# A change to a kernel

A Trainium2 kernel in Tile for eight cores. Each change is traced through the code before it is run; then its result is given, and at the end why.

## The inputs

From the reference program:

~~~python
kernel_name = 'mk_xattn_ffn_d1_seqx_r8_f20e63'
~~~

The reference program's inputs, by name, type and shape, before any split over the cores:

~~~text
x: bfloat16 [16, 128, 256]
fside_S2_0: bfloat16 [128]
ctx_2048: bfloat16 [16, 128, 256]
L0_xattn_k: bfloat16 [16, 256]
L0_ffn_w_gate: bfloat16 [256, 8]
L0_ffn_w1: bfloat16 [8, 256, 512]
L0_ffn_w3: bfloat16 [8, 256, 512]
L0_ffn_w2: bfloat16 [8, 512, 256]
~~~

## The kernel

This version passes the check below.

~~~python
import numpy as np
import ml_dtypes
from concourse import mybir
import concourse.bass as bass
from concourse.libnrt import PhysicalAddress, logical_to_physical_core_id
from concourse.kernels.custom_comms.operand import get_peer_info
F32 = mybir.dt.float32
BF = mybir.dt.bfloat16
ALU = mybir.AluOpType
AF = mybir.ActivationFunctionType
CORES = ("core_a", "core_b", "hbm")
EPS = 1e-5
C = 64
def input_shard_spec():
    return {
        "x": (None, CORES, None),
        "ctx_2048": (None, CORES, None),
        "fside_S2_0": (CORES,),
        "L0_xattn_k": (CORES, None),
    }
def phys_of(arm, q):
    lg = arm.logical - arm.logical % 8 + q
    return PhysicalAddress.from_phys(logical_to_physical_core_id(lg, arm.node_id_4), node_id=arm.node_id_4)
def const_table():
    t = np.zeros((128, 128 * 4 + 64 + 8), np.float32)
    p = np.arange(128)[:, None]
    m = np.arange(128)[None, :]
    t[:, 0:128] = p == m
    t[:, 128:256] = p + m == 127
    t[:, 256:384] = (p % 16) == (m % 16)
    t[:, 384:512] = p <= m
    t[:, 512:576] = np.arange(1, 65)[None, :]
    t[:, 576:584] = -2e-7 * np.arange(8)[None, :]
    return t.astype(ml_dtypes.bfloat16)
def kernel(tc, ins, outs):
    nc = tc.nc
    x, ctx, kk, bias = ins["x"], ins["ctx_2048"], ins["L0_xattn_k"], ins["fside_S2_0"]
    wg, w1, w3, w2 = ins["L0_ffn_w_gate"], ins["L0_ffn_w1"], ins["L0_ffn_w3"], ins["L0_ffn_w2"]
    out = outs[0]
    V = nc.vector
    ctab = nc.inline_tensor(const_table())
    zero = nc.inline_tensor(np.zeros((2, 128), ml_dtypes.bfloat16))
    with (
        tc.sbuf_pool(name="const", bufs=1) as cp,
        tc.sbuf_pool(name="work", bufs=2) as wp,
        tc.tile_pool(name="dr", bufs=1, space=bass.MemoryType.DRAM) as dp,
        tc.psum_pool(name="pbig", bufs=4) as pbig,
        tc.psum_pool(name="pt", bufs=2) as pt,
        tc.psum_pool(name="pacc", bufs=1) as pacc,
    ):
        pad = dp.tile([2, 384], BF, name="pad")
        ct = cp.tile([128, 584], BF, name="ct")
        sk = cp.tile([128, 2], BF, name="sk")
        wgs = cp.tile([128, 2, 8], BF, name="wgs")
        nc.scalar.dma_start(out=pad[:, 128:384], in_=kk[:, :])
        nc.gpsimd.dma_start(out=pad[:, 0:128], in_=zero[:, :])
        nc.gpsimd.dma_start(out=ct[:, 256:584], in_=ctab[:, 256:584])
        nc.gpsimd.dma_start(out=wgs[:], in_=wg[:, :].rearrange("(k p) e -> p k e", p=128))
        for h in range(2):
            nc.gpsimd.dma_start(out=sk[:, h:h + 1], in_=bias[h * 8:h * 8 + 8].unsqueeze(1).unsqueeze(2).to_broadcast([8, 16, 1]))
        warm = cp.tile([128, 512], BF, name="warm")
        V.memset(warm[:].bitcast(mybir.dt.uint32), 0)
        epsb = cp.tile([128, 1], F32, name="epsb")
        V.memset(epsb[:], EPS)
        ones = cp.tile([128, 128], BF, name="ones")
        V.memset(ones[:], 1.0 / 256)
        rcv = [cp.tile([128, 8, 256], BF, name="rcv%d" % h) for h in range(2)]
        nc.gpsimd.memset(rcv[0][:].bitcast(mybir.dt.uint32), 0)
        nc.gpsimd.memset(rcv[1][:].bitcast(mybir.dt.uint32), 0)
        with tc.collective(replica_groups=[list(range(8))], shared_outs=[rcv[0][:], rcv[1][:]], sems=2) as cc, tc.manual_schedule():
            body(tc, nc, cp, wp, dp, pbig, pt, pacc, rcv, cc, ctab, pad, ct, sk, wgs, warm, epsb, ones,
                 x, ctx, w1, w3, w2, out)
def body(tc, nc, cp, wp, dp, pbig, pt, pacc, rcv, cc, ctab, pad, ct, sk, wgs, warm, epsb, ones, x, ctx, w1, w3, w2, out):
    V, S, T, G, D = nc.vector, nc.scalar, nc.tensor, nc.gpsimd, nc.sync
    xs = [cp.tile([128, 256], BF, name="xs%d" % h) for h in range(2)]
    cs = [cp.tile([128, 256], BF, name="cs%d" % h) for h in range(2)]
    gt = [cp.tile([128, 256], BF, name="gt%d" % h) for h in range(2)]
    gn = [cp.tile([128, 256], BF, name="gn%d" % h) for h in range(2)]
    w1s = [cp.tile([128, 2, 2, 512], BF, name="w1s%d" % q) for q in range(4)]
    w3s = [cp.tile([128, 2, 2, 512], BF, name="w3s%d" % q) for q in range(4)]
    w2s = [cp.tile([128, 2, 4, 256], BF, name="w2s%d" % q) for q in range(4)]
    def rows(t, h):
        return t[:, h * 8:(h + 1) * 8, :].rearrange("b i l -> i b l")
    def load_w(q):
        D.dma_start(out=w1s[q][:], in_=w1[2 * q:2 * q + 2].rearrange("e (k p) i -> p e k i", p=128))
        D.dma_start(out=w3s[q][:], in_=w3[2 * q:2 * q + 2].rearrange("e (k p) i -> p e k i", p=128))
        D.dma_start(out=w2s[q][:], in_=w2[2 * q:2 * q + 2].rearrange("e (k p) i -> p e k i", p=128))
    D.dma_start(out=xs[0][:], in_=rows(x, 0))
    D.dma_start(out=ct[:, 0:256], in_=ctab[:, 0:256])
    D.dma_start(out=cs[0][:], in_=rows(ctx, 0))
    D.dma_start(out=xs[1][:], in_=rows(x, 1))
    D.dma_start(out=cs[1][:], in_=rows(ctx, 1))
    for h in range(2):
        p0 = pad[:]
        D.dma_start(out=gt[h][:], in_=bass.AP(p0.tensor, p0.offset + h * 384 + 1, [[1, 128], [1, 256]]))
    for q in range(4):
        load_w(q)
    S.preload_act_table_set("natural_log_exp_and_others")
    ident = ct[:, 0:128]
    flipm = ct[:, 128:256]
    bmask = ct[:, 256:384]
    tri = ct[:, 384:512]
    iota1 = ct[:, 512:576]
    tie = ct[:, 576:584]
    skf = cp.tile([128, 2], F32, name="skf")
    mh = [cp.tile([128, 128], BF, name="mh%d" % h) for h in range(2)]
    acc = [pacc.tile([128, 512], F32, name="acc%d" % h) for h in range(2)]
    res = [cp.tile([128, 256], F32, name="res%d" % h) for h in range(2)]
    xn = [cp.tile([128, 256], BF, name="xn%d" % h) for h in range(2)]
    P = [[cp.tile([128, 2, C], BF, name="P%d%d" % (h, q)) for q in range(4)] for h in range(2)]
    PTs = [cp.tile([128, 4, 128], BF, name="PTs%d" % h) for h in range(2)]
    wgh = cp.tile([128, 2, 2, 8], BF, name="wgh")
    z = [dict(), dict()]
    def warmup(n):
        wt = pt.tile([128, 512], F32, name="wt", tag="t")
        for i in range(n):
            T.matmul(wt[:], warm[:, 0:128], warm[:], start=True, stop=True)
    def newton(E, mv, name):
        ve = wp.tile([128, 1], F32, name="ve" + name)
        nv = wp.tile([128, 1], F32, name="nv" + name)
        y = wp.tile([128, 1], F32, name="yr" + name)
        a = wp.tile([128, 1], F32, name="ar" + name)
        I32 = mybir.dt.int32
        E.tensor_scalar(out=ve[:], in0=mv[:, 1:2], scalar1=EPS, scalar2=None, op0=ALU.add)
        E.tensor_scalar(out=nv[:], in0=mv[:, 1:2], scalar1=EPS, scalar2=-0.5, op0=ALU.add, op1=ALU.mult)
        E.tensor_scalar(out=y[:].bitcast(I32), in0=ve[:].bitcast(I32), scalar1=-0.5, scalar2=float(0x5F3759DF), op0=ALU.mult, op1=ALU.add)
        for _ in range(3):
            if E is G:
                G.tensor_tensor(out=a[:], in0=y[:], in1=y[:], op=ALU.mult)
                G.tensor_scalar(out=a[:], in0=a[:], scalar1=nv[:, 0:1], scalar2=1.5, op0=ALU.mult, op1=ALU.add)
                G.tensor_tensor(out=y[:], in0=a[:], in1=y[:], op=ALU.mult)
                continue
            E.scalar_tensor_tensor(out=a[:], in0=y[:], scalar=nv[:, 0:1], in1=y[:], op0=ALU.mult, op1=ALU.mult)
            E.scalar_tensor_tensor(out=y[:], in0=a[:], scalar=1.5, in1=y[:], op0=ALU.add, op1=ALU.mult)
        return y
    def ln_stats(h):
        st = wp.tile([128, 6], F32, name="st")
        mv = wp.tile([128, 2], F32, name="mv")
        V.bn_stats(st[:], xs[h][:])
        V.bn_aggr(mv[:], st[:])
        if h == 0:
            rs = wp.tile([128, 1], F32, name="rs")
            S.activation(rs[:], mv[:, 1:2], AF.Ln, bias=epsb[:])
            S.activation(rs[:], rs[:], AF.Exp, scale=-0.5)
        else:
            rs = newton(G, mv, "g")
        z[h].update(mv=mv, rs=rs)
    def ln_apply(h):
        v = cp.tile([128, 256], BF, name="v%d" % h)
        V.tensor_scalar(out=v[:], in0=xs[h][:], scalar1=z[h]["mv"][:, 0:1], scalar2=z[h]["rs"][:, 0:1], op0=ALU.subtract, op1=ALU.mult)
        z[h]["v"] = v
    def trans(h, src, name, evac):
        tp = pt.tile([128, 2, 128], BF, name="tp", tag="t")
        for s in range(2):
            T.transpose(tp[:, s, :], src[:, s * 128:(s + 1) * 128], ident)
        o = cp.tile([128, 2, 128], BF, name="%s%d" % (name, h))
        evac(o[:], tp[:])
        z[h][name] = o
    def toeplitz(h, evac):
        gp = pt.tile([128, 256], F32, name="gp", tag="t")
        T.matmul(gp[:], flipm, gt[h][:], start=True, stop=True)
        evac(gn[h][:], gp[:])
    def gate_prep():
        gm = pt.tile([128, 8], F32, name="gm", tag="t")
        for s in range(2):
            T.matmul(gm[:], ones[:], wgs[:, s, :], start=s == 0, stop=s == 1)
        wf = wp.tile([128, 2, 8], F32, name="wf")
        V.tensor_tensor(out=wf[:], in0=wgs[:], in1=gm[:].unsqueeze(1).to_broadcast([128, 2, 8]), op=ALU.subtract)
        V.tensor_scalar(out=wf[:], in0=wf[:], scalar1=1.0 / 30.0, scalar2=None, op0=ALU.mult)
        G.tensor_copy(wgh[:, 0], wf[:])
        G.tensor_tensor(out=wgh[:, 1], in0=wf[:], in1=wgh[:, 0], op=ALU.subtract)
    def kvm(h, s):
        kv = cp.tile([128, 8, 8, 16], BF, name="kv%d%d" % (h, s))
        V.tensor_tensor(
            out=kv[:],
            in0=z[h]["vT"][:, s, :].rearrange("p (i b) -> p i b", i=8).unsqueeze(2).to_broadcast([128, 8, 8, 16]),
            in1=z[h]["cT"][:, s, :].rearrange("p (j b) -> p j b", j=8).unsqueeze(1).to_broadcast([128, 8, 8, 16]),
            op=ALU.mult)
        z[h]["kv%d" % s] = kv
    def vxm(h):
        vx = wp.tile([128, 256], BF, name="vx")
        V.tensor_tensor(out=vx[:], in0=z[h]["v"][:], in1=cs[h][:], op=ALU.mult)
        z[h]["vx"] = vx
    def upm(h):
        up = pt.tile([128, 256], F32, name="up", tag="t")
        T.matmul(up[:], mh[h][:], z[h]["vx"][:], start=True, stop=True)
        z[h]["up"] = up
    def pum(h):
        pu = wp.tile([128, 256], BF, name="pu")
        V.tensor_tensor(out=pu[:], in0=z[h]["up"][:], in1=cs[h][:], op=ALU.mult)
        z[h]["pu"] = pu
    def resid(h):
        T.matmul(acc[h][:, 0:256], ident, xs[h][:], start=True, stop=False)
    def skipsum(h):
        T.matmul(acc[h][:, 0:256], ident, z[h]["pu"][:], start=False, stop=False)
    def conv(h, s, c):
        y = pbig.tile([128, 4, 8, 16], F32, name="y", tag="big")
        def sl(t):
            return z[h]["kv%d" % t][:, 4 * c:4 * c + 4].rearrange("p i j b -> p (i j b)")
        yo = y[:].rearrange("p i j b -> p (i j b)")
        if s == 0:
            T.matmul(yo, gn[h][:, 0:128], sl(0), start=True, stop=True)
        else:
            T.matmul(yo, gn[h][:, 128:256], sl(0), start=True, stop=False)
            T.matmul(yo, gn[h][:, 0:128], sl(1), start=False, stop=True)
        z[h]["y%d%d" % (s, c)] = y
    def ycopy(h, s, c):
        yb = wp.tile([128, 4, 8, 16], BF, name="yb", bufs=4)
        S.copy(yb[:], z[h]["y%d%d" % (s, c)][:])
        z[h]["y%d%d" % (s, c)] = yb
    def prod(h, s, c):
        src = z[h]["y%d%d" % (s, c)]
        pr = wp.tile([128, 4, 8, 16], BF, name="pr", bufs=4)
        V.tensor_tensor(
            out=pr[:], in0=src[:],
            in1=z[h]["cT"][:, s, c * 64:(c + 1) * 64].rearrange("p (i b) -> p i b", i=4).unsqueeze(2).to_broadcast([128, 4, 8, 16]),
            op=ALU.mult)
        z[h]["pr%d%d" % (s, c)] = pr
    def isum(h, s, c, last=False):
        pr = z[h]["pr%d%d" % (s, c)]
        for i in range(4):
            T.matmul(acc[h][:, s * 128:(s + 1) * 128], pr[:, i].rearrange("p j b -> p (j b)"), ident, start=False, stop=last and i == 3)
    def r_stats(h):
        sb = wp.tile([128, 256], BF, name="sb")
        S.copy(sb[:], acc[h][:, 0:256])
        st = wp.tile([128, 6], F32, name="st2")
        mv = wp.tile([128, 2], F32, name="mv2")
        V.bn_stats(st[:], acc[h][:, 0:256])
        V.bn_aggr(mv[:], st[:])
        z[h].update(sb=sb, mv2=mv)
    def r_trans(h):
        trans(h, z[h]["sb"], "sT", S.copy)
    def r_rstd(h):
        z[h]["rs2"] = newton(V, z[h]["mv2"], "v")
    def r_logits(h):
        lg = pt.tile([128, 8], F32, name="lg", tag="t")
        for s in range(2):
            for u in range(2):
                T.matmul(lg[:], z[h]["sT"][:, s, :], wgh[:, u, s, :], start=s == 0 and u == 0, stop=s == 1 and u == 1)
        nr = wp.tile([128, 8], F32, name="nr")
        V.scalar_tensor_tensor(out=nr[:], in0=lg[:], scalar=z[h]["rs2"][:, 0:1], in1=tie, op0=ALU.mult, op1=ALU.add)
        z[h]["nr"] = nr
    def r_tanh(h):
        t = wp.tile([128, 8], F32, name="t")
        S.activation(t[:], z[h]["nr"][:], AF.Tanh)
        z[h]["t"] = t
    def r_xn(h):
        V.tensor_scalar(out=xn[h][:], in0=acc[h][:, 0:256], scalar1=z[h]["mv2"][:, 0:1], scalar2=z[h]["rs2"][:, 0:1], op0=ALU.subtract, op1=ALU.mult)
    def r_top(h):
        nr = z[h]["nr"]
        m8 = wp.tile([128, 8], F32, name="m8")
        V.max(m8[:], nr[:])
        mask = wp.tile([128, 8], BF, name="mask")
        V.tensor_scalar(out=mask[:], in0=nr[:], scalar1=m8[:, 1:2], scalar2=None, op0=ALU.is_ge)
        r_xn(h)
        cum = pt.tile([128, 8], F32, name="cum", tag="t")
        T.matmul(cum[:], tri, mask[:], start=True, stop=True)
        key = wp.tile([128, 8], BF, name="key")
        V.tensor_tensor(out=key[:], in0=cum[:], in1=mask[:], op=ALU.mult)
        z[h].update(m8=m8, key=key)
    def r_P(h, q):
        V.tensor_tensor(
            out=P[h][q][:],
            in0=iota1.unsqueeze(1).to_broadcast([128, 2, C]),
            in1=z[h]["key"][:, 2 * q:2 * q + 2].unsqueeze(2).to_broadcast([128, 2, C]),
            op=ALU.is_equal)
    def r_w(h):
        t = z[h]["t"]
        tm = wp.tile([128, 8], F32, name="tm")
        V.max(tm[:], t[:])
        d = wp.tile([128, 8], F32, name="d")
        V.tensor_scalar(out=d[:], in0=t[:], scalar1=tm[:, 0:1], scalar2=None, op0=ALU.subtract)
        th = wp.tile([128, 8], F32, name="th")
        S.activation(th[:], d[:], AF.Tanh, scale=15.0)
        den = wp.tile([128, 8], F32, name="den")
        V.tensor_scalar(out=den[:], in0=th[:], scalar1=-1.0, scalar2=1.0, op0=ALU.mult, op1=ALU.add)
        V.reciprocal(den[:], den[:])
        ed = wp.tile([128, 8], F32, name="ed")
        ssum = wp.tile([128, 1], F32, name="ssum")
        V.scalar_tensor_tensor(out=ed[:], in0=th[:], scalar=1.0, in1=den[:], op0=ALU.add, op1=ALU.mult, accum_out=ssum[:])
        V.reciprocal(ssum[:], ssum[:])
        w = wp.tile([128, 8], BF, name="w")
        V.tensor_scalar(out=w[:], in0=ed[:], scalar1=ssum[:, 0:1], scalar2=None, op0=ALU.mult)
        PW = [wp.tile([128, 2, C], BF, name="PW%d" % q) for q in range(4)]
        for q in range(4):
            G.tensor_tensor(out=PW[q][:], in0=P[h][q][:], in1=w[:, 2 * q:2 * q + 2].unsqueeze(2).to_broadcast([128, 2, C]), op=ALU.mult)
        z[h]["PW"] = PW
    def r_PT(h):
        ptp = pt.tile([128, 4, 128], BF, name="ptp", tag="t")
        for q in range(4):
            T.transpose(ptp[:, q, :], z[h]["PW"][q][:].rearrange("p e c -> p (e c)"), ident)
        S.copy(PTs[h][:], ptp[:])
    U = [(0, 0), (1, 0), (2, 0), (0, 1), (1, 1), (3, 0), (2, 1), (3, 1)]
    f = {}
    def gather(k):
        if k >= len(U):
            return
        q, h = U[k]
        xgp = pt.tile([128, 2, 128], F32, name="xgp", tag="t")
        for s in range(2):
            T.matmul(xgp[:, s, :], xn[h][:, s * 128:(s + 1) * 128], P[h][q][:].rearrange("p e c -> p (e c)"), start=True, stop=True)
        xg = wp.tile([128, 2, 128], BF, name="xg", bufs=3)
        S.copy(xg[:], xgp[:])
        f[k, "xg"] = xg
    def hid(k):
        if k >= len(U):
            return
        q, h = U[k]
        xg = f[k, "xg"]
        h1 = pbig.tile([128, 2, 4, C], F32, name="h1", tag="big")
        h3 = pbig.tile([128, 2, 4, C], F32, name="h3", tag="big")
        for hp, ws in ((h1, w1s[q]), (h3, w3s[q])):
            for e in range(2):
                for ib in range(4):
                    for s in range(2):
                        T.matmul(hp[:, e, ib, :], ws[:, e, s, ib * 128:(ib + 1) * 128], xg[:, s, e * C:(e + 1) * C], start=s == 0, stop=s == 1)
        sg = wp.tile([128, 2, 4, C], BF, name="sg")
        S.activation(sg[:], h1[:], AF.Silu)
        f[k, "h3"], f[k, "sg"] = h3, sg
    def gate(k):
        h3, sg = f[k, "h3"], f[k, "sg"]
        hh = wp.tile([128, 2, 4, C], BF, name="hh")
        V.tensor_tensor(out=hh[:], in0=h3[:], in1=sg[:], op=ALU.mult)
        f[k, "hh"] = hh
    def down(k):
        q, h = U[k]
        gate(k)
        hh = f[k, "hh"]
        yp = pt.tile([128, 256], F32, name="yp", tag="t")
        for ib in range(4):
            for e in range(2):
                T.matmul(yp[e * C:(e + 1) * C, :], hh[:, e, ib, :], w2s[q][:, e, ib, :], start=ib == 0, stop=ib == 3)
        ys = wp.tile([128, 256], BF, name="ys")
        V.tensor_copy(ys[:], yp[:])
        f[k, "ys"] = ys
    def scatter(k):
        if k < 0:
            return
        q, h = U[k]
        n = [u[1] for u in U[:k]].count(h)
        T.matmul(acc[h][:, 256:512], PTs[h][:, q, :], f[k, "ys"][:], start=n == 0, stop=n == 3)
        if n == 3:
            V.tensor_tensor(out=rcv[h][:, 0, :], in0=acc[h][:, 256:512], in1=res[h][:], op=ALU.add)
            send(h)
    def send(h):
        for arm in tc.SwitchCoreId(engines=[mybir.EngineType.Pool]):
            r = arm.logical % 8
            if r != 0:
                info = get_peer_info(arm.pa, phys_of(arm, 0))
                cc.remote_dma(rcv[h][:, r, :], rcv[h][:, 0, :], remote_sem=cc.sems[h], pid=info.peer_pid,
                              routing_id=info.peer_routing_id, dma_engine_mask=info.peer_dma_mask)
            else:
                cc.wait_entry_barrier(synchronizes=[])
                tot = sum(bin(get_peer_info(phys_of(arm, q), arm.pa).peer_dma_mask).count("1") for q in range(1, 8))
                cc.wait_inc(cc.sems[h], tot, acquire=[rcv[h][:]])
        D.dma_start(
            out=out[:, :, :].rearrange("b (c h j) l -> h j b c l", c=8, h=2, j=8)[h],
            in_=rcv[h][:])
    warmup(7)
    ln_stats(0)
    ln_stats(1)
    ln_apply(0)
    S.preload_act_table_set("silu_and_others")
    trans(0, cs[0], "cT", V.tensor_copy)
    trans(0, z[0]["v"], "vT", V.tensor_copy)
    ln_apply(1)
    trans(1, cs[1], "cT", S.copy)
    trans(1, z[1]["v"], "vT", S.copy)
    warmup(3)
    kvm(0, 0)
    kvm(0, 1)
    toeplitz(0, S.copy)
    toeplitz(1, S.copy)
    G.tensor_copy(skf[:], sk[:])
    for h in range(2):
        G.tensor_scalar(out=mh[h][:], in0=bmask, scalar1=skf[:, h:h + 1], scalar2=None, op0=ALU.mult)
    vxm(0)
    conv(0, 0, 0)
    conv(0, 0, 1)
    conv(0, 1, 0)
    conv(0, 1, 1)
    upm(0)
    kvm(1, 0)
    vxm(1)
    prod(0, 0, 0)
    ycopy(0, 0, 1)
    ycopy(0, 1, 0)
    ycopy(0, 1, 1)
    gate_prep()
    resid(0)
    resid(1)
    prod(0, 0, 1)
    isum(0, 0, 0)
    pum(0)
    isum(0, 0, 1)
    prod(0, 1, 0)
    skipsum(0)
    isum(0, 1, 0)
    prod(0, 1, 1)
    conv(1, 0, 0)
    isum(0, 1, 1, True)
    kvm(1, 1)
    conv(1, 0, 1)
    r_stats(0)
    r_trans(0)
    ycopy(1, 0, 0)
    conv(1, 1, 0)
    r_rstd(0)
    r_logits(0)
    conv(1, 1, 1)
    ycopy(1, 0, 1)
    r_tanh(0)
    r_top(0)
    r_P(0, 0)
    upm(1)
    gather(0)
    prod(1, 0, 0)
    prod(1, 0, 1)
    ycopy(1, 1, 0)
    ycopy(1, 1, 1)
    hid(0)
    isum(1, 0, 0)
    isum(1, 0, 1)
    r_P(0, 1)
    pum(1)
    prod(1, 1, 0)
    prod(1, 1, 1)
    gather(1)
    skipsum(1)
    isum(1, 1, 0)
    isum(1, 1, 1, True)
    r_P(0, 2)
    r_P(0, 3)
    r_w(0)
    r_stats(1)
    hid(1)
    r_trans(1)
    down(0)
    r_PT(0)
    r_rstd(1)
    r_logits(1)
    r_tanh(1)
    gather(2)
    S.copy(res[0][:], acc[0][:, 0:256])
    S.copy(res[1][:], acc[1][:, 0:256])
    r_top(1)
    for q in range(4):
        r_P(1, q)
    hid(2)
    down(1)
    scatter(0)
    gather(3)
    r_w(1)
    hid(3)
    gather(4)
    down(2)
    scatter(1)
    r_PT(1)
    for k in range(3, 8):
        hid(k + 1)
        gather(k + 2)
        down(k)
        scatter(k - 1)
    scatter(7)
~~~

## The check

Each version is built for the chip and then run in the instruction-level simulator with its race detector on. The run must end, and the outputs must be finite and agree with the reference within bounds. A version can fail by a data race, a semaphore race, a deadlock, NaN or inf, wrong values, a read of memory that it has not written, or a refusal by the build. The simulator fills memory that was never written with NaN and refuses most reads of bytes that still belong to an earlier tile. Tile gives a tile its slot at its first write; tiles of one tag take their slots in the order in which the code first writes them, while other ready work may be reordered; a deadlock over slots is found when the kernel is built.

## Change 1, to the kernel above

~~~diff
--- before.py
+++ after.py
@@ -52,8 +52,17 @@
         ct = cp.tile([128, 584], BF, name="ct")
         sk = cp.tile([128, 2], BF, name="sk")
         wgs = cp.tile([128, 2, 8], BF, name="wgs")
+        xs = [cp.tile([128, 256], BF, name="xs%d" % h) for h in range(2)]
+        cs = [cp.tile([128, 256], BF, name="cs%d" % h) for h in range(2)]
+        def rows(t, h):
+            return t[:, h * 8:(h + 1) * 8, :].rearrange("b i l -> i b l")
         nc.scalar.dma_start(out=pad[:, 128:384], in_=kk[:, :])
+        nc.sync.dma_start(out=xs[0][:], in_=rows(x, 0))
         nc.gpsimd.dma_start(out=pad[:, 0:128], in_=zero[:, :])
+        nc.scalar.dma_start(out=cs[0][:], in_=rows(ctx, 0))
+        nc.sync.dma_start(out=xs[1][:], in_=rows(x, 1))
+        nc.sync.dma_start(out=ct[:, 0:256], in_=ctab[:, 0:256])
+        nc.gpsimd.dma_start(out=cs[1][:], in_=rows(ctx, 1))
         nc.gpsimd.dma_start(out=ct[:, 256:584], in_=ctab[:, 256:584])
         nc.gpsimd.dma_start(out=wgs[:], in_=wg[:, :].rearrange("(k p) e -> p k e", p=128))
         for h in range(2):
@@ -65,31 +74,22 @@
         ones = cp.tile([128, 128], BF, name="ones")
         V.memset(ones[:], 1.0 / 256)
         rcv = [cp.tile([128, 8, 256], BF, name="rcv%d" % h) for h in range(2)]
-        nc.gpsimd.memset(rcv[0][:].bitcast(mybir.dt.uint32), 0)
+        V.memset(rcv[0][:].bitcast(mybir.dt.uint32), 0)
         nc.gpsimd.memset(rcv[1][:].bitcast(mybir.dt.uint32), 0)
         with tc.collective(replica_groups=[list(range(8))], shared_outs=[rcv[0][:], rcv[1][:]], sems=2) as cc, tc.manual_schedule():
-            body(tc, nc, cp, wp, dp, pbig, pt, pacc, rcv, cc, ctab, pad, ct, sk, wgs, warm, epsb, ones,
-                 x, ctx, w1, w3, w2, out)
-def body(tc, nc, cp, wp, dp, pbig, pt, pacc, rcv, cc, ctab, pad, ct, sk, wgs, warm, epsb, ones, x, ctx, w1, w3, w2, out):
+            body(tc, nc, cp, wp, dp, pbig, pt, pacc, rcv, cc, ctab, pad, ct, sk, wgs, xs, cs, warm, epsb, ones,
+                 w1, w3, w2, out)
+def body(tc, nc, cp, wp, dp, pbig, pt, pacc, rcv, cc, ctab, pad, ct, sk, wgs, xs, cs, warm, epsb, ones, w1, w3, w2, out):
     V, S, T, G, D = nc.vector, nc.scalar, nc.tensor, nc.gpsimd, nc.sync
-    xs = [cp.tile([128, 256], BF, name="xs%d" % h) for h in range(2)]
-    cs = [cp.tile([128, 256], BF, name="cs%d" % h) for h in range(2)]
     gt = [cp.tile([128, 256], BF, name="gt%d" % h) for h in range(2)]
     gn = [cp.tile([128, 256], BF, name="gn%d" % h) for h in range(2)]
     w1s = [cp.tile([128, 2, 2, 512], BF, name="w1s%d" % q) for q in range(4)]
     w3s = [cp.tile([128, 2, 2, 512], BF, name="w3s%d" % q) for q in range(4)]
     w2s = [cp.tile([128, 2, 4, 256], BF, name="w2s%d" % q) for q in range(4)]
-    def rows(t, h):
-        return t[:, h * 8:(h + 1) * 8, :].rearrange("b i l -> i b l")
     def load_w(q):
         D.dma_start(out=w1s[q][:], in_=w1[2 * q:2 * q + 2].rearrange("e (k p) i -> p e k i", p=128))
         D.dma_start(out=w3s[q][:], in_=w3[2 * q:2 * q + 2].rearrange("e (k p) i -> p e k i", p=128))
         D.dma_start(out=w2s[q][:], in_=w2[2 * q:2 * q + 2].rearrange("e (k p) i -> p e k i", p=128))
-    D.dma_start(out=xs[0][:], in_=rows(x, 0))
-    D.dma_start(out=ct[:, 0:256], in_=ctab[:, 0:256])
-    D.dma_start(out=cs[0][:], in_=rows(ctx, 0))
-    D.dma_start(out=xs[1][:], in_=rows(x, 1))
-    D.dma_start(out=cs[1][:], in_=rows(ctx, 1))
     for h in range(2):
         p0 = pad[:]
         D.dma_start(out=gt[h][:], in_=bass.AP(p0.tensor, p0.offset + h * 384 + 1, [[1, 128], [1, 256]]))
@@ -112,38 +112,17 @@
     wgh = cp.tile([128, 2, 2, 8], BF, name="wgh")
     z = [dict(), dict()]
     def warmup(n):
-        wt = pt.tile([128, 512], F32, name="wt", tag="t")
+        wt = pbig.tile([128, 512], F32, name="wt", tag="big")
         for i in range(n):
             T.matmul(wt[:], warm[:, 0:128], warm[:], start=True, stop=True)
-    def newton(E, mv, name):
-        ve = wp.tile([128, 1], F32, name="ve" + name)
-        nv = wp.tile([128, 1], F32, name="nv" + name)
-        y = wp.tile([128, 1], F32, name="yr" + name)
-        a = wp.tile([128, 1], F32, name="ar" + name)
-        I32 = mybir.dt.int32
-        E.tensor_scalar(out=ve[:], in0=mv[:, 1:2], scalar1=EPS, scalar2=None, op0=ALU.add)
-        E.tensor_scalar(out=nv[:], in0=mv[:, 1:2], scalar1=EPS, scalar2=-0.5, op0=ALU.add, op1=ALU.mult)
-        E.tensor_scalar(out=y[:].bitcast(I32), in0=ve[:].bitcast(I32), scalar1=-0.5, scalar2=float(0x5F3759DF), op0=ALU.mult, op1=ALU.add)
-        for _ in range(3):
-            if E is G:
-                G.tensor_tensor(out=a[:], in0=y[:], in1=y[:], op=ALU.mult)
-                G.tensor_scalar(out=a[:], in0=a[:], scalar1=nv[:, 0:1], scalar2=1.5, op0=ALU.mult, op1=ALU.add)
-                G.tensor_tensor(out=y[:], in0=a[:], in1=y[:], op=ALU.mult)
-                continue
-            E.scalar_tensor_tensor(out=a[:], in0=y[:], scalar=nv[:, 0:1], in1=y[:], op0=ALU.mult, op1=ALU.mult)
-            E.scalar_tensor_tensor(out=y[:], in0=a[:], scalar=1.5, in1=y[:], op0=ALU.add, op1=ALU.mult)
-        return y
     def ln_stats(h):
         st = wp.tile([128, 6], F32, name="st")
         mv = wp.tile([128, 2], F32, name="mv")
+        rs = wp.tile([128, 1], F32, name="rs")
         V.bn_stats(st[:], xs[h][:])
         V.bn_aggr(mv[:], st[:])
-        if h == 0:
-            rs = wp.tile([128, 1], F32, name="rs")
-            S.activation(rs[:], mv[:, 1:2], AF.Ln, bias=epsb[:])
-            S.activation(rs[:], rs[:], AF.Exp, scale=-0.5)
-        else:
-            rs = newton(G, mv, "g")
+        S.activation(rs[:], mv[:, 1:2], AF.Ln, bias=epsb[:])
+        S.activation(rs[:], rs[:], AF.Exp, scale=-0.5)
         z[h].update(mv=mv, rs=rs)
     def ln_apply(h):
         v = cp.tile([128, 256], BF, name="v%d" % h)
@@ -230,34 +209,35 @@
         z[h].update(sb=sb, mv2=mv)
     def r_trans(h):
         trans(h, z[h]["sb"], "sT", S.copy)
-    def r_rstd(h):
-        z[h]["rs2"] = newton(V, z[h]["mv2"], "v")
     def r_logits(h):
         lg = pt.tile([128, 8], F32, name="lg", tag="t")
         for s in range(2):
             for u in range(2):
                 T.matmul(lg[:], z[h]["sT"][:, s, :], wgh[:, u, s, :], start=s == 0 and u == 0, stop=s == 1 and u == 1)
-        nr = wp.tile([128, 8], F32, name="nr")
-        V.scalar_tensor_tensor(out=nr[:], in0=lg[:], scalar=z[h]["rs2"][:, 0:1], in1=tie, op0=ALU.mult, op1=ALU.add)
-        z[h]["nr"] = nr
-    def r_tanh(h):
-        t = wp.tile([128, 8], F32, name="t")
-        S.activation(t[:], z[h]["nr"][:], AF.Tanh)
-        z[h]["t"] = t
-    def r_xn(h):
-        V.tensor_scalar(out=xn[h][:], in0=acc[h][:, 0:256], scalar1=z[h]["mv2"][:, 0:1], scalar2=z[h]["rs2"][:, 0:1], op0=ALU.subtract, op1=ALU.mult)
+        z[h]["lg"] = lg
     def r_top(h):
-        nr = z[h]["nr"]
-        m8 = wp.tile([128, 8], F32, name="m8")
+        mv, lg = z[h]["mv2"], z[h]["lg"]
+        I32 = mybir.dt.int32
+        ve, nv, y0, a1, y1, a2, y2 = [wp.tile([128, 1], F32, name="nw%d" % i) for i in range(7)]
+        nr, m8, t = [wp.tile([128, 8], F32, name="rt%d" % i) for i in range(3)]
+        mask = wp.tile([128, 8], BF, name="mask")
+        key = wp.tile([128, 8], BF, name="key")
+        cum = pt.tile([128, 8], F32, name="cum", tag="t")
+        V.tensor_scalar(out=ve[:], in0=mv[:, 1:2], scalar1=EPS, scalar2=None, op0=ALU.add)
+        V.tensor_scalar(out=nv[:], in0=mv[:, 1:2], scalar1=EPS, scalar2=-0.5, op0=ALU.add, op1=ALU.mult)
+        V.tensor_scalar(out=y0[:].bitcast(I32), in0=ve[:].bitcast(I32), scalar1=-0.5, scalar2=float(0x5F3759DF), op0=ALU.mult, op1=ALU.add)
+        V.scalar_tensor_tensor(out=a1[:], in0=y0[:], scalar=nv[:, 0:1], in1=y0[:], op0=ALU.mult, op1=ALU.mult)
+        V.scalar_tensor_tensor(out=nr[:], in0=lg[:], scalar=y0[:, 0:1], in1=tie, op0=ALU.mult, op1=ALU.add)
+        V.scalar_tensor_tensor(out=y1[:], in0=a1[:], scalar=1.5008909, in1=y0[:], op0=ALU.add, op1=ALU.mult)
         V.max(m8[:], nr[:])
-        mask = wp.tile([128, 8], BF, name="mask")
+        V.scalar_tensor_tensor(out=a2[:], in0=y1[:], scalar=nv[:, 0:1], in1=y1[:], op0=ALU.mult, op1=ALU.mult)
         V.tensor_scalar(out=mask[:], in0=nr[:], scalar1=m8[:, 1:2], scalar2=None, op0=ALU.is_ge)
-        r_xn(h)
-        cum = pt.tile([128, 8], F32, name="cum", tag="t")
         T.matmul(cum[:], tri, mask[:], start=True, stop=True)
-        key = wp.tile([128, 8], BF, name="key")
+        V.scalar_tensor_tensor(out=y2[:], in0=a2[:], scalar=1.5000006, in1=y1[:], op0=ALU.add, op1=ALU.mult)
+        S.activation(t[:], lg[:], AF.Tanh, scale=y2[:, 0:1])
+        V.tensor_scalar(out=xn[h][:], in0=acc[h][:, 0:256], scalar1=mv[:, 0:1], scalar2=y2[:, 0:1], op0=ALU.subtract, op1=ALU.mult)
         V.tensor_tensor(out=key[:], in0=cum[:], in1=mask[:], op=ALU.mult)
-        z[h].update(m8=m8, key=key)
+        z[h].update(t=t, key=key)
     def r_P(h, q):
         V.tensor_tensor(
             out=P[h][q][:],
@@ -266,21 +246,16 @@
             op=ALU.is_equal)
     def r_w(h):
         t = z[h]["t"]
-        tm = wp.tile([128, 8], F32, name="tm")
+        tm, d, th, den, ed = [wp.tile([128, 8], F32, name="rw%d" % i) for i in range(5)]
+        ssum = wp.tile([128, 1], F32, name="ssum")
+        w = wp.tile([128, 8], BF, name="w")
         V.max(tm[:], t[:])
-        d = wp.tile([128, 8], F32, name="d")
-        V.tensor_scalar(out=d[:], in0=t[:], scalar1=tm[:, 0:1], scalar2=None, op0=ALU.subtract)
-        th = wp.tile([128, 8], F32, name="th")
+        G.tensor_scalar(out=d[:], in0=t[:], scalar1=tm[:, 0:1], scalar2=None, op0=ALU.subtract)
         S.activation(th[:], d[:], AF.Tanh, scale=15.0)
-        den = wp.tile([128, 8], F32, name="den")
-        V.tensor_scalar(out=den[:], in0=th[:], scalar1=-1.0, scalar2=1.0, op0=ALU.mult, op1=ALU.add)
+        G.tensor_scalar(out=den[:], in0=th[:], scalar1=-1.0, scalar2=1.0, op0=ALU.mult, op1=ALU.add)
         V.reciprocal(den[:], den[:])
-        ed = wp.tile([128, 8], F32, name="ed")
-        ssum = wp.tile([128, 1], F32, name="ssum")
         V.scalar_tensor_tensor(out=ed[:], in0=th[:], scalar=1.0, in1=den[:], op0=ALU.add, op1=ALU.mult, accum_out=ssum[:])
-        V.reciprocal(ssum[:], ssum[:])
-        w = wp.tile([128, 8], BF, name="w")
-        V.tensor_scalar(out=w[:], in0=ed[:], scalar1=ssum[:, 0:1], scalar2=None, op0=ALU.mult)
+        G.tensor_scalar(out=w[:], in0=ed[:], scalar1=ssum[:, 0:1], scalar2=None, op0=ALU.divide)
         PW = [wp.tile([128, 2, C], BF, name="PW%d" % q) for q in range(4)]
         for q in range(4):
             G.tensor_tensor(out=PW[q][:], in0=P[h][q][:], in1=w[:, 2 * q:2 * q + 2].unsqueeze(2).to_broadcast([128, 2, C]), op=ALU.mult)
@@ -318,6 +293,8 @@
         S.activation(sg[:], h1[:], AF.Silu)
         f[k, "h3"], f[k, "sg"] = h3, sg
     def gate(k):
+        if (k, "hh") in f:
+            return
         h3, sg = f[k, "h3"], f[k, "sg"]
         hh = wp.tile([128, 2, 4, C], BF, name="hh")
         V.tensor_tensor(out=hh[:], in0=h3[:], in1=sg[:], op=ALU.mult)
@@ -363,11 +340,11 @@
     S.preload_act_table_set("silu_and_others")
     trans(0, cs[0], "cT", V.tensor_copy)
     trans(0, z[0]["v"], "vT", V.tensor_copy)
+    kvm(0, 0)
     ln_apply(1)
     trans(1, cs[1], "cT", S.copy)
     trans(1, z[1]["v"], "vT", S.copy)
     warmup(3)
-    kvm(0, 0)
     kvm(0, 1)
     toeplitz(0, S.copy)
     toeplitz(1, S.copy)
@@ -405,23 +382,21 @@
     r_trans(0)
     ycopy(1, 0, 0)
     conv(1, 1, 0)
-    r_rstd(0)
     r_logits(0)
     conv(1, 1, 1)
-    ycopy(1, 0, 1)
-    r_tanh(0)
     r_top(0)
     r_P(0, 0)
     upm(1)
     gather(0)
+    ycopy(1, 0, 1)
     prod(1, 0, 0)
     prod(1, 0, 1)
+    r_P(0, 1)
     ycopy(1, 1, 0)
     ycopy(1, 1, 1)
     hid(0)
     isum(1, 0, 0)
     isum(1, 0, 1)
-    r_P(0, 1)
     pum(1)
     prod(1, 1, 0)
     prod(1, 1, 1)
@@ -431,25 +406,26 @@
     isum(1, 1, 1, True)
     r_P(0, 2)
     r_P(0, 3)
-    r_w(0)
+    gate(0)
     r_stats(1)
     hid(1)
     r_trans(1)
+    r_w(0)
     down(0)
     r_PT(0)
-    r_rstd(1)
     r_logits(1)
-    r_tanh(1)
+    r_top(1)
     gather(2)
     S.copy(res[0][:], acc[0][:, 0:256])
     S.copy(res[1][:], acc[1][:, 0:256])
-    r_top(1)
-    for q in range(4):
+    for q in range(2):
         r_P(1, q)
     hid(2)
     down(1)
     scatter(0)
     gather(3)
+    for q in range(2, 4):
+        r_P(1, q)
     r_w(1)
     hid(3)
     gather(4)
~~~

### Trace

1. Hunks in order.
 - `kernel`: `xs`, `cs` and `rows` move out of `body`. Their five loads move ahead of the collective, with `cs[0]` on the scalar queue and `cs[1]` on gpsimd.
 - `rcv[0]` memset moves from gpsimd to Vector; the `body` arguments change.
 - `warmup`: `wt` moves from `pt` tag `t` (2 slots) to `pbig` tag `big` (4 slots).
 - `newton` goes; `ln_stats` uses Ln/Exp for both halves.
 - `r_rstd`, `r_tanh`, `r_xn` fold into `r_top`; `lg` stays in PSUM longer.
 - `r_w`: three ops go to Pool, one with `ALU.divide`.
 - `gate` becomes idempotent; the order of `kvm(0, 0)`, `ycopy(1, 0, 1)`, `r_P`, `r_w(0)`, `r_top(1)` and `gate(0)` changes.

2. Names and arguments. The call passes `... sk, wgs, xs, cs, warm, epsb, ones, w1, w3, w2, out`, which matches the new signature in order. `body` uses `x` and `ctx` only in the removed loads. No call to `newton`, `r_rstd`, `r_tanh` or `r_xn` remains. `z[h]["nr"]` and `z[h]["m8"]` have no reader left outside `r_top`; `t`, `key` and `lg` are set before use.

3. Moved loads. `cs[0]` on the ACT queue is HWDGE and `cs[1]` on Pool is SWDGE. Could a cast be refused? The old lines loaded the same operands on sync, so there is no cast. Shapes stay [128, 8, 32]-like against 256 columns. `ct[:, 0:256]` and `ct[:, 256:584]` cover disjoint columns. Each reader in `body` accesses the tile itself, so Tile adds the completion wait.

4. `rcv[0]` memset on Vector. uint32 zero over 8*256*2 = 4096 bytes is 1024 words, aligned. Could a peer's remote write into rank 0's `rcv[0]` come before this memset? The memset precedes `tc.collective(... shared_outs=[rcv[0][:], rcv[1][:]] ...)`, which names the tile; the writer's engine is thereby a tracked access ahead of the collective. The code that raises the ready signal is not printed. In time, peers send after `scatter(5)`, and no printed line drops an edge.

5. `wt` in `big`. [128,512] F32 is one 2 KiB bank, the size of `y`. It has no reader, so it is released after its matmuls. Two `wt` then four `y` for half 0: the tiles are 1, 2, then 3, 4, 5, 6, with 5 and 6 taking the slots of the `wt` tiles, whose writes precede on the same PE queue. PSUM total stays 4 + 2 + 2 = 8 banks.

6. `big` from there. `conv(1,0,0)` and the next three can take the slots of half 0's four `y` tiles, freed by `prod(0, 0, 0)` and the three `ycopy(0, ...)`, all earlier. `hid(0)` needs two slots: (1,0,0) is freed by `ycopy(1, 0, 0)`, and (1,0,1) by `ycopy(1, 0, 1)`, now after `gather(0)` but before `hid(0)`. Does Scalar reach that copy? Its queue is ycopy(1,0,0), Tanh, xg copy, ycopy(1,0,1). The xg copy waits on `xn[0]` and `P[0][0]`, both written by Vector before `prod(1, 0, 1)`, which is the op that needs the copy. No cycle. `hid(1)` takes the other pair, freed by the last two ycopies. `hid(2)` takes the pair of `hid(0)`, freed by Silu and `gate(0)`.

7. `yb` has 4 slots: three for half 0, the fourth (1,0,0), then (1,0,1) reuses the slot read by `prod(0, 0, 1)`. That prod is earlier on Vector, as are the two for the last reuses.

8. Tag `t`, two slots, half 0: `sT` tp in A, `lg` in B, `cum` in A after the `sT` copy, `up` in B after `lg`, `xgp` in A after `cum`. Is `lg` still held when `up` wants B? Its last reader is `S.activation(t[:], lg[:], AF.Tanh, scale=y2[:, 0:1])`. That waits on `y2`, which Vector writes before `key`, and `y2` does not depend on `cum` or `up`. So B frees. `up` then lives to `pum(1)`, while `gather(0)` uses A; `gather(1)` comes after `pum(1)`. Half 1: tp, `yp`, `ptp`, `lg`, `cum`, `xgp`, each with its reader issued before the second next tile. `lg` and `cum` hold both slots only within `r_top`.

9. `r_top` reads. `ve`, `nv`, `y0`, `a1`, `y1`, `a2`, `y2` are each written before read. `y0` bytes are written as int32 and read as fp32, both 4 bytes. `nr = lg*y0 + tie` has one PSUM input, in0; the scalar and `tie` are in SBUF. `xn` reads `acc` from Vector while Scalar may read `lg`: different banks. The mask uses the raw guess `y0`, about 3.5 % off. Does that alter the top two? `y0` is one positive factor per token, so order holds; only the 2e-7 tie scale shifts relatively, by that percentage.

10. Values. `a1 = -0.5*v*y0*y0`, `y1 = (a1 + 1.5008909)*y0`: relative error from 3.4e-2 to under 1e-3. The second round with 1.5000006 squares that to about 1e-6. This is ample for bf16 `xn`. Tanh without `tie` changes by at most 1.4e-6. `ln_stats(1)` with Ln, Exp has its bias `epsb` and precedes `preload_act_table_set("silu_and_others")` on the same queue; `rs` has two slots for two halves.

11. `r_w`. `d`, `den`, `w` on Pool read SBUF tiles only. Pointer scalars on Pool `tensor_scalar` are of the form of the `mh` line. `w = ed / ssum` equals the old reciprocal product; `ssum` is at least 1, since the maximum expert gives `th` = 0 and `ed` = 1. `den` = 1 - th lies in 1..2, so no inf. Whether Pool takes `ALU.divide` the Trainium skill does not say; no printed line excludes it.

12. Cycle through `r_w(0)`: Vector `tm`, Pool `d`, Scalar `th`, Pool `den`, Vector reciprocal, Pool `w`, `PW`, PE `r_PT(0)`. Before `th` on Scalar stand the `hid(1)` Silu and the sT copy for half 1, needing PE work and `sb`, all issued earlier. PE's `down(0)` precedes `r_PT(0)`, and its `hh` comes from the early `gate(0)`; the repeat returns at once. Closed.

13. Half 1 `P`: q = 0, 1 come before `gather(3)`, unit (0, 1), and `gather(4)`, unit (1, 1). q = 2, 3 come before `r_w(1)`, which multiplies all four, and before `gather(6)`. `kvm(0, 0)` follows both half-0 transposes it reads.

14. `acc` bank: `scatter(0)` with start clears the bits of the whole bank, including columns 0:256, but not the data, as the Trainium skill's PSUM page says. `res[0]` and `xn[0]` are read before it anyway, and the residual sum is complete by then. Half 1 keeps the same order, with `r_top(1)` and `res[1]` ahead of its scatters.

15. Weighing: no failure found. The riskiest new access is the late Scalar read of `lg` in a two-slot tag, closed by `y2` being written without needing any later `t` tile. What remains open is `ALU.divide` on Pool and the ready signal behind the Vector memset. The forecast is a pass.

Verdict before the run: it passes the check (chance of passing: 82 in 100).

### Result

The version was refused by the build.

~~~text
AssertionError: tensor_scalar on nc.gpsimd: op0=divide and op1=bypass must each be one of bypass, add, subtract, mult, max, min, is_equal, is_gt, is_ge, is_le, is_lt, the Pool engine's TENSOR_SCALAR op set (neuron-cc: NCC_IXCG966 "Instruction engine check failed (Pool)"; a bit-vector op pair is a Vector-engine-only form there, NCC_IBIR766). not_equal and the bit-vector ops run on nc.vector.tensor_scalar; divide, pow, mod and abs_max on neither engine's tensor_scalar
~~~

## Trying a fix

Steps 11 and 15 of the trace left exactly this point open. The refused call is `G.tensor_scalar(out=w[:], in0=ed[:], scalar1=ssum[:, 0:1], scalar2=None, op0=ALU.divide)` in `r_w`, the only printed use of `ALU.divide`: the message's op0=divide is its op0, and op1=bypass is the unset second op. Vector's `tensor_scalar` refuses divide too, so `ssum` needs its reciprocal before a Pool multiply.

~~~diff
--- before.py
+++ after.py
@@ -256,5 +256,6 @@
         V.reciprocal(den[:], den[:])
         V.scalar_tensor_tensor(out=ed[:], in0=th[:], scalar=1.0, in1=den[:], op0=ALU.add, op1=ALU.mult, accum_out=ssum[:])
-        G.tensor_scalar(out=w[:], in0=ed[:], scalar1=ssum[:, 0:1], scalar2=None, op0=ALU.divide)
+        V.reciprocal(ssum[:], ssum[:])
+        G.tensor_scalar(out=w[:], in0=ed[:], scalar1=ssum[:, 0:1], scalar2=None, op0=ALU.mult)
         PW = [wp.tile([128, 2, C], BF, name="PW%d" % q) for q in range(4)]
         for q in range(4):
~~~

The reciprocal and the product are the forms of the passing kernel, and mult is in the Pool set of the message; the other Pool ops use subtract, mult and add. The added Vector op follows the accumulation on its own queue and waits on nothing new, so no cycle or slot arises. What may still show is a fault that the build had not reached, such as a slot order in the two-slot tag `t` or the moved memset. Chance of passing: 86 in 100.

The patched version passed the check.

The run confirms that with `V.reciprocal(ssum[:], ssum[:])` and `ALU.mult` the build accepts the version and the check passes; the patched version was not run on a chip. The patch cures the fault for the check. It gives up only the single-instruction quotient, since `w` stays on Pool, and adds one Vector op. No other printed line uses `ALU.divide`. The other hunks passed together, and no run tested one alone.

## Why change 1 failed

The rule comes from the message: a Pool `tensor_scalar` takes each of its two ops only from a fixed set, and divide is outside it. Moving the line to Vector unchanged would not help.

Before the change these lines were protected by their form: `V.reciprocal(ssum[:], ssum[:])`, then a Vector multiply. The other two ops that the change moved to Pool in `r_w` use subtract, mult and add, all in the set.

On a chip. The build refuses this version, so no program exists and nothing reaches a chip.

The trace in hindsight. Step 11 named the right instruction and left open whether Pool takes `ALU.divide`. Step 15 went wrong: it called the late Scalar read of `lg` the riskiest point, listed the divide as open, and still forecast a pass with nothing printed to show that Pool takes it.

The printed code gave a warning: the passing kernel normalises with `V.reciprocal(ssum[:], ssum[:])` followed by `ALU.mult`, takes `V.reciprocal(den[:], den[:])` in the same function, and contains no `ALU.divide` at all. Its Pool `tensor_scalar` lines, `newton`'s calls through `E` included, use only mult and add. The comparison in step 11 with the `mh` line covered only the pointer scalar, because that line's op is mult. The evidence was an op new to the kernel, placed on Pool, not proof of refusal; the full op list appears only in the message.

Step 3 also misstates a shape: `rows` yields [8, 16, 256], eight positions by 16 batch rows by 256 columns, to fill a [128, 256] tile, not "[128, 8, 32]-like". The loads are unchanged in shape, so nothing turned on it. Step 1 counts five loads for `xs` and `cs`; four are theirs, and the fifth that moved is that of `ct[:, 0:256]`. The trace named no second fault. Its slot and value checks agree with the pass of the patched version.

To carry over. When a change moves a `tensor_scalar` to Pool and gives it a new ALU op, check both `op0` and `op1` against Pool's op set. Divide is in neither Pool's nor Vector's `tensor_scalar`, so a quotient by a computed value such as `ssum` cannot be one `tensor_scalar`; a Vector `reciprocal` and a multiply is the form that passed here.
